# A change to a kernel

A Trainium2 kernel in raw Bass. Each change is traced through the code before it is run; then its result is given, and at the end why.

## The inputs

From the reference program:

~~~python
kernel_name = 'mk_macaron_d1_jaxref_r4_7463c1'
~~~

The reference program's inputs, by name, type and shape:

~~~text
L0_attn_x: float32 [4, 1024, 256]
L0_attn_Wq: float32 [256, 256]
L0_attn_bq: float32 [256]
L0_attn_Wk: float32 [256, 256]
L0_attn_bk: float32 [256]
L0_attn_Wv: float32 [256, 256]
L0_attn_bv: float32 [256]
L0_attn_Wo: float32 [256, 256]
L0_attn_bo: float32 [256]
L0_attn_J_attn: float32 [16, 16, 16]
L0_attn_lambda_attn: float32 []
L0_ffn_Wg: float32 [256, 8]
L0_ffn_W_in: float32 [8, 256, 1024]
L0_ffn_W_out: float32 [8, 512, 256]
~~~

## The kernel

This version passes the check below. Parts that the changes do not touch are left out, as marked.

~~~python
from contextlib import ExitStack
import concourse.bass as bass
from concourse import mybir
F32 = mybir.dt.float32
F32R = mybir.dt.float32r
BF16 = mybir.dt.bfloat16
I32 = mybir.dt.int32
ALU = mybir.AluOpType
ACT = mybir.ActivationFunctionType
AX = mybir.AxisListType
P = 128
BATCH, SEQ, D = 4, 1024, 256
TOK = BATCH * SEQ
NT = TOK // P
KD = D // P
EXP, TOPK, FF = 8, 2, 512
CAP = 1280
ST = CAP // P
# ... lines 19 to 25 stand in the diff
    def __init__(self, nc, ctx):
        self.nc, self.ctx = nc, ctx
# ... lines 28 to 33 left out
    def part(self, eng):
        eng.sem_inc(self.step_sem("parted"), 1)
    def sb(self, name, shape, dt=F32, ctx=None):
        return (ctx or self.ctx).enter_context(self.nc.sbuf_tensor(name, shape, dt))
    def ps(self, name, shape, ctx=None, dt=F32):
        return (ctx or self.ctx).enter_context(self.nc.psum_tensor(f"{name}_psum", shape, dt))
    def sems_again(self, prefix, names):
        if prefix not in self.kept:
            self.kept[prefix] = self.sems(prefix, names)
        return self.kept[prefix]
    def clear_again(self, eng):
        for sems in self.kept.values():
            for sem in sems:
                eng.sem_clear(sem)
    def sem(self, name):
        return self.ctx.enter_context(self.nc.semaphore(name))
    def sems(self, prefix, names):
        return [self.sem(f"{prefix}_{n}") for n in names.split()]
def chain(kit, eng, sem):
    def link(ins):
        kit.steps[sem] = kit.steps.get(sem, 0) + 1
        ins.then_inc(kit.step_sem(sem), 1)
        eng.wait_ge(kit.step_sem(sem), kit.steps[sem])
    return link
def loop_chain(kit, eng, sem, i, steps):
    start = kit.steps.get(sem, 0)
    def link(ins):
        link.done += 1
        ins.then_inc(kit.step_sem(sem), 1)
        eng.wait_ge(kit.step_sem(sem), i * steps + (start + link.done))
    link.done = 0
# ... lines 65 to 67 left out
    kit.steps[sem] = kit.steps.get(sem, 0) + trips * steps
def constants(kit):
    nc = kit.nc
    c = {
# ... lines 72 to 76 left out
        "rank_i": kit.sb("rank_i", [P, EXP], I32),
        "spots": kit.sb("spots", [P, P]),
# ... lines 79 to 84 stand in the diff
        "stats": kit.sb("stats", [P, NT, 6]),
    }
# ... lines 87 to 89 left out
GH = 4
NG = HEADS // GH
HP = 32
# ... lines 93 to 102 stand in the diff
    x_in = kit.sems("const_x_in", "0 1 2 3")
    rank_i = c["rank_i"]
    with nc.Block() as block:
        @block.sync
        def _(sp):
            xv = x_dram.rearrange("(t p) d -> p t d", p=P)
            for q in range(4):
                n = NT // 4
                sp.dma_start(c["x"][:, q * n * D:(q + 1) * n * D].rearrange("p (t d) -> p t d", d=D),
# ... lines 112 to 119 stand in the diff
            for q in range(4):
                dve.wait_ge(x_in[q], 16)
                with nc.vector.Fori(0, NT // 4 // 4) as i:
                    for u in range(4):
                        tile_stats(nc, c, i * 4 + (q * NT // 4 + u)).then_inc(stats_done, 1)
            dve.wait_ge(stats_done, NT)
        @block.gpsimd
        def _(pool):
# ... lines 128 to 140 left out
            link(nc.gpsimd.affine_select(out=c["before_tile"][:], in_=c["before_tile"][:], compare_op=ALU.is_ge, fill=0.0,
                                         base=-1, pattern=[[1, NK]], channel_multiplier=-1))
            link(nc.gpsimd.iota(c["spots_i"][:], pattern=[[1, P]], base=0, channel_multiplier=0))
# ... lines 144 to 150 stand in the diff
    link(nc.vector.tensor_scalar(mean, mean, 0.5, None, ALU.mult))
    link(nc.vector.tensor_tensor(a, me, mo, ALU.subtract))
    link(nc.vector.tensor_tensor(a, a, a, ALU.mult))
# ... lines 154 to 160 stand in the diff
    link(nc.vector.tensor_scalar(b, b, -0.5, 1.5, ALU.mult, ALU.add))
# ... lines 162 to 164 left out
def expert_weights(kit, ctx, r):
# ... lines 166 to 184 stand in the diff
    PIECES = 4
    N = NK // PIECES
    with ExitStack() as ctx:
        sb = lambda n, s, dt=F32: kit.sb(f"r{r}_{n}", s, dt, ctx)
        ps = lambda n, s: kit.ps(f"r{r}_{n}", s, ctx)
# ... lines 190 to 195 stand in the diff
        hot_bf = sb("hot_bf", [P, TOPK, NT, EXP], BF16)
        earlier = sb("earlier", [NK, NK, EXP], BF16)
        best, rk, slot, keep, column, within = (sb(n, [P, TOPK, NT]) for n in ("best", "rk", "slot", "keep", "column", "within"))
        slot_i, tile_i, within_i, number_i = (sb(n, [P, NK], I32) for n in ("slot_i", "tile_i", "within_i", "number_i"))
        number = sb("number", [P, NK])
        den, sums = sb("den", [P, U]), sb("sums", [P, NT])
# ... lines 202 to 233 stand in the diff
            def _(dve):
# ... lines 235 to 261 left out
                nc.vector.tensor_tensor(held["lo"][0][:], held["raw"][:], held["hi"][0][:].bitcast(F32),
                                        ALU.subtract).then_inc(w_rest, 1)
# ... lines 264 to 283 left out
                for z in range(PIECES):
# ... lines 285 to 289 left out
                    nc.vector.tensor_tensor(is_within[:, kts, :], c["spots"][:].unsqueeze(1).to_broadcast([P, N, P]),
                                            flat(within)[:, kts].unsqueeze(2).to_broadcast([P, N, P]), ALU.is_equal).then_inc(within_made, 1)
                    dve.wait_ge(is_made, z + 1)
                    if z >= 2:
# ... lines 294 to 315 stand in the diff
                nc.scalar.activation(rstd[:], tmp[2][:], ACT.Sqrt).then_inc(root_done, 1)
# ... lines 317 to 340 left out
            def _(pe):
# ... lines 342 to 348 left out
                def project(t):
                    pe.wait_ge(xnT_ready, t + 1)
                    for k in range(KD):
                        last = nc.tensor.matmul(lg[t // U][:, t % U, :], xnT[t % R][:, k, :], wg[:, k, :], start=(k == 0), stop=(k == KD - 1))
                    last.then_inc(logits_done, 1)
# ... lines 354 to 368 left out
                for kt in range(NK):
# ... lines 370 to 374 left out
                    if kt % N == N - 1:
# ... lines 376 to 412 stand in the diff
                body(i, 0, True)
# ... lines 414 to 416 left out
        with nc.Block() as block:
            @block.sync
            def _(sp):
                sp.sem_inc(w_rest, NW)
# ... lines 421 to 453 stand in the diff
                def slots_lo(e, ci):
                    c0, n = CHUNKS[ci]
# ... lines 456 to 458 left out
                def body(i, u, more):
                    e = i * 2 + u
                    def hidden(ci):
# ... lines 462 to 465 left out
                        for f in range(KF):
# ... lines 467 to 473 left out
                            dve.wait_ge(hid_done, m + 1 + HID0)
                            nc.vector.tensor_copy(h_hi[h][:, f, 0:n], hid[q][:, 0:n]).then_inc(h_hi_done, 1)
# ... lines 476 to 481 stand in the diff
                        nc.vector.tensor_tensor(w_lo[1 - u][:, a:b], w_raw[:, a:b], w_hi[1 - u][:, a:b].bitcast(F32),
# ... lines 483 to 488 stand in the diff
                    if more:
# ... lines 490 to 499 left out
            def _(act):
# ... lines 501 to 506 left out
                def body(i, u, more):
                    e = i * 2 + u
                    def gelu(ci):
                        n = CHUNKS[ci][1]
                        for f in range(KF):
# ... lines 512 to 514 left out
                            act.wait_ge(hid_done, m + 1)
# ... lines 516 to 527 stand in the diff
                            act.wait_ge(w_loaded, (e + 1) * 32)
                            act.wait_ge(o_done, e * ST + O0)
# ... lines 530 to 551 left out
            def _(pe):
                pe.sem_inc(s_lo_done, 1)
                pe.sem_inc(res_ready, RES0)
                def transposes(e, u, tile, ci):
                    c0, n = CHUNKS[ci]
                    if ci == 0:
                        pe.wait_ge(slots_in[u], (tile + 1) * 16 * ST)
# ... lines 559 to 565 stand in the diff
                    e = i * 2 + u
# ... lines 567 to 583 left out
                    def down(ci):
                        c0, n = CHUNKS[ci]
                        h = (u * NC + ci) % 2
# ... lines 587 to 593 stand in the diff
                                last = nc.tensor.matmul(o_ps[(u * ST + c0 // P + j) % 2][:, 0:D],
# ... lines 595 to 608 left out
                    down(2)
# ... lines 610 to 690 stand in the diff
    proj = {"w": w, "raw": sb("w_raw", [P, PROJ_W + KD * P]), "loads": 3 + 2 * KD + 2 + 1,
            "hi": sb("w_hi", [P, PROJ_W + KD * P], F32R), "lo": sb("w_lo", [P, PROJ_W + KD * P], F32R),
# ... lines 693 to 698 stand in the diff
    for m, name in enumerate(("WqT", "WkT", "WvT")):
# ... lines 700 to 708 left out
def load_group(eng, group, packs, v_dram, gi, sem):
    qp, kp, vg = group
    rows = packs.rearrange("n a (r j) c -> n (a r) (j c)", j=GH)[bass.ds(gi, 1), :, :]
    for t, to, at, n in ((qp, 0, 0, 4 * HD), (qp, 4 * HD, 0, 2 * HD), (kp, 0, 4 * HD, 2 * HD), (kp, 2 * HD, 4 * HD, 4 * HD)):
        eng.dma_start(t[to:to + n, :, :].rearrange("p j c -> p (j c)").bitcast(F32),
                      rows[:, at:at + n, :].rearrange("o p c -> (o p) c")).then_inc(sem, 16)
    eng.dma_start(vg[:].rearrange("p t h c -> p t (h c)"),
                  v_dram[bass.ds(gi, 1), :, :, :].rearrange("o t p c -> p (o t) c")).then_inc(sem, 16)
GROUP_LOADS = 5
# ... lines 718 to 724 stand in the diff
        sb = lambda n, s, dt=F32: kit.sb(f"q_{n}", s, dt, ctx)
        ps = lambda n, s: kit.ps(f"q_{n}", s, ctx)
        mean, rstd = sb("mean", [P, NT]), sb("rstd", [P, NT])
        tmp = [sb(f"tmp{i}", [P, NT]) for i in range(3)]
        w_hi, w_lo, bias, bv, lam = (proj[n] for n in ("hi", "lo", "bias", "bv", "lam"))
# ... lines 730 to 735 left out
        tp = ps("tp", [P, KD, QC])
# ... lines 737 to 745 stand in the diff
        jt = lambda a, g: a[:, PROJ_W + g * P:PROJ_W + (g + 1) * P]
# ... lines 747 to 758 stand in the diff
                    for half in range(2):
# ... lines 760 to 789 left out
            def _(pool):
                nc.gpsimd.memset(vals[:], 0.0).then_inc(v_ready, 1)
                pool.wait_ge(v_ready, 1)
                nc.gpsimd.memset(vals[:, :, :, HD:HD + 1], 1.0).then_inc(v_ready, 1)
                with nc.gpsimd.Fori(0, 2 * BATCH) as i:
                    for g in range(KD):
                        for n, (name, hi, lo) in enumerate((("q", Q_HI, Q_LO), ("k", K_HI, K_LO), ("tk", TK_HI, TK_LO))):
                            pool.wait_ge(hi_done, i * 10 + g * 5 + (1, 3, 4)[n])
                            nc.gpsimd.tensor_tensor(pack[g][:, lo, :], full[name][g][:], pack[g][:, hi, :].bitcast(F32),
                                                    ALU.subtract).then_inc(pool_lo, 1)
# ... lines 800 to 807 stand in the diff
                    for u in range(U):
# ... lines 809 to 836 left out
                def body(b, more):
                    for half in range(2):
# ... lines 839 to 849 left out
                        for u in range(U):
# ... lines 851 to 863 stand in the diff
                def body(b, more):
                    for half in range(2):
                        i = b * 2 + half
                        for g in range(KD):
                            if g == 1 and (more or half == 0):
                                x_high(i + 1, 1 - half)
                            for m in range(2):
# ... lines 871 to 878 left out
                                else:
                                    nc.scalar.activation(full["k"][g][:], y_ps[n % 2][:], ACT.Identity,
# ... lines 881 to 886 stand in the diff
            def _(pe):
                pe.wait_ge(proj["split"], 3)
# ... lines 889 to 918 left out
                def body(b, more):
                    for half in range(2):
                        i = b * 2 + half
                        go_on = more or half == 0
                        first_products(i, half)
                        if go_on:
                            transposes(i + 1)
                        q_or_k(i, half, 1, 0)
                        tangents(i, 0)
                        q_or_k(i, half, 1, 1)
                        tangents(i, 1)
                        for u in range(U):
                            values(i, half, u)
# ... lines 932 to 937 left out
EARLY = (BATCH - 1) * HEADS * 2
def of_heads(o_dram):
    return o_dram.rearrange("g (j r) (a c) -> (g j) r a c", j=GH, a=2)
def attend(kit, c, packs, v_dram, o_dram, inv_dram, bo_dram, group, group_in):
    nc, x = kit.nc, c["x"]
    GROUPS = BATCH * NG
    NB = 3
# ... lines 945 to 952 left out
    UNITS = [(0, 0), (3, 0), (1, 0), (4, 0), (2, 0), (5, 0), (4, 1), (6, 0), (5, 1), (7, 0), (6, 1), (7, 1)]
    NU = len(UNITS)
    with ExitStack() as ctx:
        sb = lambda n, s, dt=F32: kit.sb(f"a_{n}", s, dt, ctx)
# ... lines 957 to 966 left out
        sums = sb("sums", [EARLY, QC])
# ... lines 968 to 970 left out
        o_ps = ps("o", [P, QC])
# ... lines 972 to 976 left out
        stored = kit.sems("a_stored", "0 1")
# ... lines 978 to 981 left out
        SHARE = [2] * (NS * GH)
# ... lines 983 to 1036 left out
                def body(g, u):
                    for s in range(NS):
                        for z, (kt, col, q0, w, lead) in enumerate(on_diagonal(s)):
                            if z == 0:
                                pool.wait_ge(weighed, 2 + g * NS * GH + (s + 1) * GH)
                                kit.part(pool)
                            block_w = wts[(u * NS + s) % 2][:, :, col:col + P]
                            nc.gpsimd.affine_select(out=block_w, in_=block_w, compare_op=ALU.is_ge, fill=0.0, base=0,
                                                    pattern=[[0, GH], [1, P]], channel_multiplier=-1).then_inc(cleared, 1)
# ... lines 1046 to 1089 left out
                def store(g, ch):
                    act.wait_ge(o_taken, 1 + g * 2 + ch + 1)
                    nc.scalar.dma_start(o_dram.rearrange("g p c -> (g p) c")[bass.ds(g * P, P), ch * QC:(ch + 1) * QC],
                                        o_sb[ch][:]).then_inc(stored[ch], 16)
# ... lines 1094 to 1194 left out
def project_out(kit, c, o_dram, inv_dram, wo_dram):
    nc, x = kit.nc, c["x"]
    U = QC // P
    with ExitStack() as ctx:
        wo = kit.sb("p_wo", [P, KD, D], F32, ctx)
        sums = kit.sb("p_sums", [P, QC], F32, ctx)
        o, inv, mean = ([kit.sb(f"p_{n}{u}", [P, KD, QC], F32, ctx) for u in range(2)] for n in ("o", "inv", "mean"))
        NY = U
        y_ps = [kit.ps(f"p_y{u}", [P, QC], ctx) for u in range(NY)]
        wo_in, sums_in, inverted, inv_out, averaged, y_done, y_read, stats_done = kit.sems(
            "p", "wo_in sums_in inverted inv_out averaged y_done y_read stats_done")
# ... lines 1206 to 1216 left out
                def load(b, half):
                    sp.wait_ge(averaged, b * 2 + half + 1)
                    for k in range(KD):
                        heads = bass.ds(b * HEADS + k * HK, HK)
                        sp.dma_start(o[half][:, k, :], of_heads(o_dram)[heads, 0:HD, half, :]).then_inc(o_in[half], 16)
                        sp.dma_start(inv[half][:, k, :], inv_of[heads, half:half + 1, :]
                                     .to_broadcast([HK, HD, QC])).then_inc(o_in[half], 16)
# ... lines 1224 to 1251 left out
            def _(pool):
                pool.sem_inc(y_done, 2 * U)
                with nc.gpsimd.Fori(0, BATCH) as b:
                    for half in range(2):
                        pool.wait_ge(o_in[half], (b + 1) * NL * 16)
                        kit.part(pool)
                        pool.wait_ge(y_done, (b * 2 + half + 1) * U)
                        nc.gpsimd.tensor_tensor(mean[half][:], o[half][:], inv[half][:], ALU.mult).then_inc(averaged, 1)
# ... lines 1260 to 1274 left out
def program(nc, x, w, out):
# ... lines 1276 to 1310 stand in the diff
    import concourse.bacc as bacc
# ... lines 1312 to 1333 left out
~~~

## The check

Each version is built for the chip and then run in the instruction-level simulator with its race detector on. The run must end, and the outputs must be finite and agree with the reference within bounds. A version can fail by a data race, a semaphore race, a deadlock, NaN or inf, wrong values, a read of memory that it has not written, or a refusal by the build. The simulator fills memory that was never written with NaN and refuses most reads of bytes that still belong to an earlier tile. The race detector takes semaphore waits and drains, with what follows from them, as order. Queue order serves between TensorE's matmuls and transposes, except in the row-tile case below; on another engine it does not order a compute instruction's write after an earlier compute instruction's read, whatever the distance. It also counts as data races, when nothing orders them, two engines on one PSUM bank and 32-partition quadrant, reads included; two matmuls from different row tiles of one tiling mode into one bank and quadrant; and two Pool instructions in which different Q7 cores both read or both write the same 16 partitions, the cores being counted from each operand's start partition. A wait on an engine's compute instruction covers its earlier compute instructions. Most reads of SBUF or PSUM bytes last written under another tensor's name are refused, padding included.

## Change 1, to the kernel above

~~~diff
--- before.py
+++ after.py
@@ -19,7 +19,7 @@
 KF = FF // P
 NK = TOPK * NT
 SLOTS = EXP * ST
-NOWHERE = 1 << 20
+ROW = 264
 LN_EPS = 1e-5
 CHUNKS = [(0, 512), (512, 512), (1024, 256)]
 class Kit:
@@ -79,6 +79,8 @@
         "spots_i": kit.sb("spots_i", [P, P], I32),
         "lane": kit.sb("lane", [P, 1]),
         "lane_i": kit.sb("lane_i", [P, 1], I32),
+        "aside": kit.sb("aside", [P, SLOTS]),
+        "aside_i": kit.sb("aside_i", [P, SLOTS], I32),
         "before_tile": kit.sb("before_tile", [NK, NK]),
         "wg": kit.sb("wg", [P, KD, EXP]),
         "x": kit.sb("x_res", [P, NT * D]),
@@ -93,10 +95,9 @@
 PACK = 6 * HD
 KT = SEQ // P
 QC = 512
-ZEROS = TOPK * TOK // (8 * P)
 def tile_stats(nc, c, t):
     return nc.vector.bn_stats(c["stats"][:].rearrange("p t s -> p (t s)")[:, bass.ds(t * 6, 6)], c["x"][:, bass.ds(t * D, D)])
-def build_constants(kit, c, x_dram, wg_dram, ydram):
+def build_constants(kit, c, x_dram, wg_dram, sum_dram):
     nc = kit.nc
     stats_done, wg_in, blank_ready = kit.sems("const", "stats_done wg_in blank_ready")
     c["zeroed"] = kit.sem("zeroed")
@@ -112,8 +113,8 @@
                              xv[:, q * n:(q + 1) * n, :]).then_inc(x_in[q], 16)
             sp.dma_start(c["wg"][:], wg_dram.rearrange("(k p) e -> p k e", p=P)).then_inc(wg_in, 16)
             sp.wait_ge(blank_ready, 1)
-            for q in range(ZEROS):
-                sp.dma_start(ydram[q * 8 * P:(q + 1) * 8 * P, :].rearrange("(p j) c -> p (j c)", p=P), c["blank"][:]).then_inc(c["zeroed"], 16)
+            for q in range(2):
+                sp.dma_start(sum_dram[TOK + q * CAP // 2:TOK + (q + 1) * CAP // 2, :].rearrange("(p j) c -> p (j c)", p=P), c["blank"][:]).then_inc(c["zeroed"], 16)
             sp.wait_ge(wg_in, 16)
         @block.vector
         def _(dve):
@@ -144,7 +145,9 @@
             link(nc.gpsimd.tensor_copy(c["spots"][:], c["spots_i"][:]))
             link(nc.gpsimd.iota(c["lane_i"][:], pattern=[[0, 1]], base=0, channel_multiplier=1))
             link(nc.gpsimd.tensor_copy(c["lane"][:], c["lane_i"][:]))
-def rstd_of(nc, link, mean, rstd, stats, tmp, root_ready, act_ready):
+            link(nc.gpsimd.iota(c["aside_i"][:].rearrange("p (e j) -> p e j", e=EXP), pattern=[[0, EXP], [P, ST]], base=TOK + P, channel_multiplier=1))
+            link(nc.gpsimd.tensor_copy(c["aside"][:], c["aside_i"][:]))
+def rstd_of(nc, link, mean, rstd, stats, tmp, root_ready, act_ready, done=1):
     me, qe, mo, qo = stats[:, :, 1], stats[:, :, 2], stats[:, :, 4], stats[:, :, 5]
     a, b, ve = tmp
     link(nc.vector.tensor_tensor(mean, me, mo, ALU.add))
@@ -154,7 +157,7 @@
     link(nc.vector.tensor_tensor(b, qe, qo, ALU.add))
     link(nc.vector.tensor_scalar(b, b, 1.0 / D, LN_EPS, ALU.mult, ALU.add))
     nc.vector.scalar_tensor_tensor(ve, a, 0.25, b, ALU.mult, ALU.add).then_inc(root_ready, 1)
-    nc.vector.wait_ge(act_ready, 1)
+    nc.vector.wait_ge(act_ready, done)
     link(nc.vector.reciprocal(a, rstd))
     link(nc.vector.tensor_tensor(b, a, a, ALU.mult))
     link(nc.vector.tensor_tensor(b, b, ve, ALU.mult))
@@ -166,19 +169,20 @@
     sb = lambda n, dt=F32: kit.sb(f"e{r}_{n}", [P, NIN + NOUT], dt, ctx)
     whole = lambda n: kit.sb(f"e{r}_{n}", [P, SLOTS], I32, ctx)
     return {"raw": sb("w_raw"), "hi": [sb(f"w_hi{u}", F32R) for u in range(2)], "lo": [sb(f"w_lo{u}", F32R) for u in range(2)],
-            "token": whole("token"), "y_row": whole("y_row"),
-            "slots": [kit.sb(f"e{r}_slots{u}", [P, ST * D], F32, ctx) for u in range(2)],
+            "token": whole("token"), "sum_row": whole("sum_row"),
+            "choice": [kit.sb(f"e{r}_choice{k}", [P, SLOTS], F32, ctx) for k in range(TOPK)],
+            "slots": [kit.sb(f"e{r}_slots{u}", [P, ST * ROW], F32, ctx) for u in range(2)],
             "slots_in": kit.sems(f"e{r}_slots_in", "0 1")}
 def gather_slots(pool, held, xn_dram, e, j):
     at = e * ST + j
-    pool.indirect_dma_start(held["slots"][e % 2][:, j * D:(j + 1) * D], None, xn_dram,
+    pool.indirect_dma_start(held["slots"][e % 2][:, j * ROW:(j + 1) * ROW], None, xn_dram,
                             bass.IndirectOffsetOnAxis(ap=held["token"][:, at:at + 1], axis=0)).then_inc(held["slots_in"][e % 2], 16)
 def load_weights(eng, weights, w_in_dram, w_out_dram, e, sem):
     eng.dma_start(weights["raw"][:, 0:NIN].rearrange("p (k f) -> p k f", k=KD),
                   w_in_dram.rearrange("e (k p) f -> p (e k) f", p=P)[:, bass.ds(e * KD, KD), :]).then_inc(sem, 16)
     eng.dma_start(weights["raw"][:, NIN:].rearrange("p (k d) -> p k d", k=KF),
                   w_out_dram.rearrange("e (k p) d -> p (e k) d", p=P)[:, bass.ds(e * KF, KF), :]).then_inc(sem, 16)
-def route(kit, c, r, w_in_dram, w_out_dram, xn_dram, gates, held):
+def route(kit, c, r, w_in_dram, w_out_dram, xn_dram, sum_dram, held):
     nc, x, wg = kit.nc, c["x"], c["wg"]
     CH, R, AHEAD = 2, 4, 2
     U = NT // CH
@@ -190,6 +194,7 @@
         mean, rstd = sb("mean", [P, NT]), sb("rstd", [P, NT])
         tmp = [sb(f"tmp{i}", [P, NT]) for i in range(3)]
         xn = sb("xn", [P, NT * D])
+        gates = sb("gates", [P, NT, ROW - D])
         xnT = [sb(f"xnT{u}", [P, KD, P]) for u in range(R)]
         prob, pick = sb("prob", [P, U, EXP]), sb("pick", [P, U, EXP])
         hot, spot = (sb(n, [P, TOPK, NT, EXP]) for n in ("hot", "spot"))
@@ -202,32 +207,38 @@
         is_within = sb("is_within", [P, NK, P], BF16)
         is_column = [sb(f"is_column{u}", [P, N, SLOTS], BF16) for u in range(2)]
         valued = [sb(f"valued{u}", [P, N, 2 * SLOTS], BF16) for u in range(2)]
-        row, none, second = sb("row", [P, SLOTS]), sb("none", [P, SLOTS]), sb("second", [P, SLOTS])
+        row, none = sb("row", [P, SLOTS]), sb("none", [P, SLOTS])
         tp = [ps(f"tp{u}", [P, 512]) for u in range(R)]
         lg_ps = [ps(f"lg{i}", [P, 512]) for i in range(CH)]
         rank_ps, list_ps = ps("rank", [P, 512]), ps("list", [P, 512])
         lg = [a[:, 0:U * EXP].rearrange("p (t e) -> p t e", e=EXP) for a in lg_ps]
         listed_ps, per_tile = list_ps[:, 0:2 * SLOTS], list_ps[0:NK, 2 * SLOTS:2 * SLOTS + EXP]
         (root_ready, root_done, normed, tposed, xnT_ready, logits_done, centred, powered, hot_ready, tiles_counted,
-         tiles_added, ranked, numbered, is_made, lane_made, within_made, column_made, piece_read, listed, list_ready, rows_out, w_loaded, w_split, w_rest) = kit.sems_again(
+         tiles_added, ranked, numbered, is_made, lane_made, within_made, column_made, piece_read, listed, list_ready, rows_out, gates_clear, gates_ready, gates_out, sums_out, w_loaded, w_split, w_rest) = kit.sems_again(
             "route", "root_ready root_done normed tposed xnT_ready logits_done centred powered hot_ready tiles_counted "
-            "tiles_added ranked numbered is_made lane_made within_made column_made piece_read listed list_ready rows_out w_loaded w_split w_rest")
+            "tiles_added ranked numbered is_made lane_made within_made column_made piece_read listed list_ready rows_out gates_clear gates_ready gates_out sums_out w_loaded w_split w_rest")
         with nc.Block() as block:
             @block.sync
             def _(sp):
                 load_weights(nc.sync, held, w_in_dram, w_out_dram, 0, w_loaded)
                 for q in range(NT // 4):
                     sp.wait_ge(normed, (q + 1) * 4)
-                    sp.dma_start(xn_dram.rearrange("(t p) d -> p t d", p=P)[:, q * 4:(q + 1) * 4, :],
+                    sp.dma_start(xn_dram.rearrange("(t p) d -> p t d", p=P)[:, q * 4:(q + 1) * 4, 0:D],
                                  xn[:, q * 4 * D:(q + 1) * 4 * D].rearrange("p (t d) -> p t d", d=D)).then_inc(rows_out, 16)
-                sp.wait_ge(c["zeroed"], 16 * ZEROS)
+                sp.dma_start(sum_dram[0:TOK, :].rearrange("(t p) d -> p t d", p=P), x[:].rearrange("p (t d) -> p t d", d=D)).then_inc(sums_out, 16)
+                sp.wait_ge(gates_ready, TOPK)
+                sp.dma_start(xn_dram.rearrange("(t p) d -> p t d", p=P)[:, :, D:], gates[:]).then_inc(gates_out, 16)
+                sp.wait_ge(c["zeroed"], 2 * 16)
+                sp.wait_ge(sums_out, 16)
             @block.gpsimd
             def _(pool):
                 link = chain(kit, pool, "pool_step")
+                nc.gpsimd.memset(gates[:], 0.0).then_inc(gates_clear, 1)
                 link(nc.gpsimd.iota(number_i[:], pattern=[[1, NK]], base=1, channel_multiplier=0))
                 nc.gpsimd.tensor_copy(number[:], number_i[:]).then_inc(numbered, 1)
                 pool.wait_ge(rows_out, 16 * (NT // 4))
-                pool.wait_ge(list_ready, 2)
+                pool.wait_ge(gates_out, 16)
+                pool.wait_ge(list_ready, 1)
                 for j in range(ST):
                     gather_slots(nc.gpsimd, held, xn_dram, 0, j)
             @block.vector
@@ -294,22 +305,27 @@
                         dve.wait_ge(piece_read, z - 1)
                     nc.vector.tensor_tensor(valued[z % 2][:, :, SLOTS:], is_column[z % 2][:],
                                             number[:, kts].unsqueeze(2).to_broadcast([P, N, SLOTS]), ALU.mult).then_inc(column_made, 1)
+                    if z == 0:
+                        link(nc.vector.tensor_tensor(best[:], best[:], keep[:], ALU.mult))
+                        link(nc.vector.tensor_tensor(sums[:], best[:, 0, :], best[:, 1, :], ALU.add))
+                        link(nc.vector.tensor_scalar(sums[:], sums[:], 1e-9, None, ALU.max))
+                        link(nc.vector.reciprocal(sums[:], sums[:]))
+                        link(nc.vector.tensor_scalar(sums[:], sums[:], 0.5, None, ALU.mult))
+                        dve.wait_ge(gates_clear, 1)
+                        for k in range(TOPK):
+                            nc.vector.tensor_tensor(gates[:, :, k], best[:, k, :], sums[:], ALU.mult).then_inc(gates_ready, 1)
                 dve.wait_ge(listed, 1)
                 lane, tile = listed_ps[:, 0:SLOTS], listed_ps[:, SLOTS:]
-                link(nc.vector.tensor_scalar(none[:], tile, 0.0, float(NOWHERE), ALU.is_equal, ALU.mult))
-                link(nc.vector.tensor_scalar(second[:], tile, float(NT + 1), -float(TOK), ALU.is_ge, ALU.mult))
+                first, second = (a[:] for a in held["choice"])
+                link(nc.vector.tensor_scalar(second, tile, float(NT + 1), None, ALU.is_ge))
                 link(nc.vector.tensor_scalar(row[:], tile, float(P), -float(P), ALU.mult, ALU.add))
                 link(nc.vector.tensor_tensor(row[:], row[:], lane, ALU.add))
-                link(nc.vector.tensor_tensor(second[:], second[:], row[:], ALU.add))
-                nc.vector.tensor_scalar(held["token"][:], second[:], 0.0, None, ALU.max).then_inc(list_ready, 1)
-                nc.vector.tensor_tensor(held["y_row"][:], row[:], none[:], ALU.add).then_inc(list_ready, 1)
-                link(nc.vector.tensor_tensor(best[:], best[:], keep[:], ALU.mult))
-                link(nc.vector.tensor_tensor(sums[:], best[:, 0, :], best[:, 1, :], ALU.add))
-                link(nc.vector.tensor_scalar(sums[:], sums[:], 1e-9, None, ALU.max))
-                link(nc.vector.reciprocal(sums[:], sums[:]))
-                link(nc.vector.tensor_scalar(sums[:], sums[:], 0.5, None, ALU.mult))
-                for k in range(TOPK):
-                    link(nc.vector.tensor_tensor(gates[:, k, :], best[:, k, :], sums[:], ALU.mult))
+                link(nc.vector.scalar_tensor_tensor(row[:], second, -float(TOK), row[:], ALU.mult, ALU.add))
+                nc.vector.tensor_scalar(held["token"][:], row[:], 0.0, None, ALU.max).then_inc(list_ready, 1)
+                link(nc.vector.tensor_scalar(none[:], tile, 0.0, None, ALU.is_equal))
+                link(nc.vector.tensor_tensor(none[:], none[:], c["aside"][:], ALU.mult))
+                link(nc.vector.tensor_tensor(held["sum_row"][:], row[:], none[:], ALU.add))
+                link(nc.vector.tensor_scalar(first, second, -1.0, 1.0, ALU.mult, ALU.add))
             @block.scalar
             def _(act):
                 act.wait_ge(root_ready, 1)
@@ -376,37 +392,34 @@
                         last.then_inc(piece_read, 1)
                 pe.wait_ge(piece_read, PIECES)
                 pe.sem_inc(listed, 1)
-def experts(kit, c, r, w_in_dram, w_out_dram, xn_dram, ydram, spare, held):
+def experts(kit, c, r, w_in_dram, w_out_dram, xn_dram, sum_dram, held, out_dram):
     nc = kit.nc
     with ExitStack() as ctx:
         sb = lambda n, s, dt=F32: kit.sb(f"e{r}_{n}", s, dt, ctx)
         ps = lambda n, s: kit.ps(f"e{r}_{n}", s, ctx)
         w_raw, w_hi, w_lo = held["raw"], held["hi"], held["lo"]
-        slots, slots_in, y_row = held["slots"], held["slots_in"], held["y_row"]
+        slots, slots_in, sum_row = held["slots"], held["slots_in"], held["sum_row"]
         s_hi, s_lo = sb("s_hi", [P, KD, CAP], F32R), sb("s_lo", [P, KD, CAP], F32R)
         act_a = [sb(f"act_a{u}", [P, 512]) for u in range(2)]
         hid = [sb(f"hid{u}", [P, 512]) for u in range(2)]
         h_hi = [sb(f"h_hi{u}", [P, KF, 512], F32R) for u in range(2)]
         h_lo = [sb(f"h_lo{u}", [P, KF, 512], F32R) for u in range(2)]
-        res = [sb(f"res{u}", [P, D]) for u in range(4)]
+        res = [sb(f"res{j}", [P, D]) for j in range(ST)]
+        by_choice = [sb(f"by_choice{k}", [P, ST]) for k in range(TOPK)]
+        gate = [sb(f"gate{u}", [P, ST]) for u in range(2)]
         tp = ps("tp", [P, KD, 512])
         a_ps = [ps(f"a{u}", [P, 512]) for u in range(2)]
         g_ps = [ps(f"g{u}", [P, 512]) for u in range(2)]
         o_ps = [ps(f"o{u}", [P, 512]) for u in range(2)]
         (w_loaded, w_split, w_rest, s_tposed, s_hi_done, s_lo_done, a_done, g_done, gelu_done, hid_done,
-         h_hi_done, h_lo_done, o_done, res_ready) = kit.sems_again(
+         h_hi_done, h_lo_done, o_done, res_ready, res_free, gate_parts, gate_ready, copied) = kit.sems_again(
             "experts", "w_loaded w_split w_rest s_tposed s_hi_done s_lo_done a_done g_done gelu_done hid_done "
-            "h_hi_done h_lo_done o_done res_ready")
-        y_sent = kit.sems(f"e{r}_y_sent", "0 1 2 3")
+            "h_hi_done h_lo_done o_done res_ready res_free gate_parts gate_ready copied")
+        added = kit.sem(f"e{r}_added")
         NC, NW = len(CHUNKS), len(W_PARTS)
         w_in_at = lambda w, k, f: w[:, k * 2 * FF + f * P:k * 2 * FF + (f + 1) * P]
         w_out_at = lambda w, k: w[:, NIN + k * D:NIN + (k + 1) * D]
-        HID0, O0, RES0, Y0 = 2, 2 * ST, 2, 16
-        RB = len(res)
-        sent_in = lambda q, n: len([m for m in range(n) if m % RB == q])
-        BODY = 2 * ST
-        SENT = sent_in(0, BODY) * 16
-        assert all(sent_in(q, BODY) * 16 == SENT for q in range(RB))
+        HID0, O0, RES0 = 2, 2 * ST, 2 * ST
         m_ = lambda u, ci, f: (u * NC + ci) * KF + f
         def in_turn(eng, body):
             with eng.Fori(0, EXP // 2 - 1) as i:
@@ -421,33 +434,33 @@
                 for e in range(1, EXP):
                     sp.wait_ge(w_rest, e * NW)
                     load_weights(nc.sync, held, w_in_dram, w_out_dram, e, w_loaded)
+                if out_dram is not None:
+                    sp.wait_ge(added, EXP * ST * 16)
+                    sp.dma_start(out_dram.rearrange("(p r) d -> p (r d)", p=P), sum_dram[0:TOK, :].rearrange("(p r) d -> p (r d)", p=P)).then_inc(copied, 16)
+                    sp.wait_ge(copied, 16)
             @block.gpsimd
             def _(pool):
-                last_row = nc.gpsimd.to_reg(TOPK * TOK - 1)
-                link = chain(kit, pool, "pool_step")
-                for q in range(RB):
-                    link(nc.gpsimd.memset(res[q][:], 0.0))
-                for q in range(RB):
-                    nc.gpsimd.dma_start(spare[q], res[q][:, 0:16]).then_inc(y_sent[q], Y0)
+                last_row = nc.gpsimd.to_reg(TOK + CAP - 1)
                 def send(e, ci):
                     c0, n = CHUNKS[ci]
                     for j in range(c0 // P, (c0 + n) // P):
                         pool.wait_ge(res_ready, e * ST + j + 1 + RES0)
                         kit.part(pool)
-                        b = e % 2 * ST + j
                         at = e * ST + j
-                        nc.gpsimd.indirect_dma_start(ydram, bass.IndirectOffsetOnAxis(ap=y_row[:, at:at + 1], axis=0), res[b % RB][:], None,
-                                                     bounds_check=last_row, oob_is_err=False).then_inc(y_sent[b % RB], 16)
+                        nc.gpsimd.indirect_dma_start(sum_dram, bass.IndirectOffsetOnAxis(ap=sum_row[:, at:at + 1], axis=0), res[j][:], None,
+                                                     bounds_check=last_row, oob_is_err=True, compute_op=ALU.add).then_inc(added, 16)
                 for e in range(EXP):
                     if e + 1 < EXP:
                         if e:
                             pool.wait_ge(s_tposed, e * NC)
                         for j in range(ST):
                             gather_slots(nc.gpsimd, held, xn_dram, e + 1, j)
+                    if e:
+                        pool.wait_ge(added, e * ST * 16)
+                    pool.sem_inc(res_free, 1)
                     for ci in range(NC):
                         send(e, ci)
-                for q in range(RB):
-                    pool.wait_ge(y_sent[q], Y0 + EXP // 2 * SENT)
+                pool.wait_ge(added, EXP * ST * 16)
             @block.vector
             def _(dve):
                 dve.sem_inc(o_done, O0)
@@ -476,6 +489,14 @@
                             dve.wait_ge(h_hi_done, m + 1)
                             nc.vector.tensor_tensor(h_lo[h][:, f, 0:n], hid[q][:, 0:n],
                                                     h_hi[h][:, f, 0:n].bitcast(F32), ALU.subtract).then_inc(h_lo_done, 1)
+                    def gates(e, u, tile):
+                        dve.wait_ge(slots_in[u], (tile + 1) * 16 * ST)
+                        for k in range(TOPK):
+                            nc.vector.tensor_tensor(by_choice[k][:], slots[u][:].rearrange("p (j w) -> p j w", w=ROW)[:, :, D + k],
+                                                    held["choice"][k][:, bass.ds(e * ST, ST)], ALU.mult).then_inc(gate_parts, 1)
+                        dve.wait_ge(gate_parts, (e + 1) * TOPK)
+                        dve.wait_ge(res_ready, (e + 1) * ST)
+                        nc.vector.tensor_tensor(gate[u][:], by_choice[0][:], by_choice[1][:], ALU.add).then_inc(gate_ready, 1)
                     def weights_rest(z):
                         a, b = W_PARTS[z]
                         dve.wait_ge(w_split, e * NW + z + 1)
@@ -483,6 +504,7 @@
                                                 ALU.subtract).then_inc(w_rest, 1)
                     hidden(0)
                     slots_lo(e, 2)
+                    gates(e, u, i)
                     if more:
                         weights_rest(0)
                     hidden(1)
@@ -516,12 +538,13 @@
                             nc.scalar.activation(act_a[q][:, 0:n], a_ps[q][:, 0:n], ACT.Gelu).then_inc(gelu_done, 1)
                     def results(ci):
                         c0, n = CHUNKS[ci]
+                        if ci == 0:
+                            act.wait_ge(res_free, e + 1)
+                            act.wait_ge(gate_ready, e + 1)
                         for j in range(c0 // P, (c0 + n) // P):
                             m = e * ST + j
                             act.wait_ge(o_done, m + 1 + O0)
-                            b = u * ST + j
-                            act.wait_ge(y_sent[b % RB], Y0 + SENT * i + b // RB * 16)
-                            nc.scalar.copy(res[b % RB][:], o_ps[(u * ST + j) % 2][:, 0:D]).then_inc(res_ready, 1)
+                            nc.scalar.activation(res[j][:], o_ps[(u * ST + j) % 2][:, 0:D], ACT.Copy, scale=gate[u][:, j:j + 1]).then_inc(res_ready, 1)
                     def weights_high(z):
                         a, b = W_PARTS[z]
                         if z == 0:
@@ -559,7 +582,7 @@
                     pe.wait_ge(s_lo_done, e * NC + ci + 1)
                     for j in range(n // P):
                         for k in range(KD):
-                            at = (c0 // P + j) * D + k * P
+                            at = (c0 // P + j) * ROW + k * P
                             last = nc.tensor.transpose(tp[:, k, j * P:(j + 1) * P], slots[u][:, at:at + P], c["ident"][:])
                     last.then_inc(s_tposed, 1)
                 def body(i, u, more):
@@ -587,7 +610,7 @@
                         pe.wait_ge(h_lo_done, e * NC * KF + (ci + 1) * KF + HID0)
                         for j in range(n // P):
                             m = e * ST + c0 // P + j
-                            pe.wait_ge(res_ready, m + 1)
+                            pe.wait_ge(res_ready, m + 1 + RES0 - 2)
                             terms = [(w, s, k) for k in range(KF)
                                      for w, s in ((w_hi[u], h_hi[h]), (w_lo[u], h_hi[h]), (w_hi[u], h_lo[h]))]
                             for z, (w, s, k) in enumerate(terms):
@@ -610,81 +633,6 @@
                 transposes(0, 0, 0, 0)
                 transposes(0, 0, 0, 1)
                 in_turn(nc.tensor, body)
-def combine(kit, c, r, ydram, gates, out_dram, proj=None):
-    nc, x = kit.nc, c["x"]
-    U, NB = 4, 4
-    with ExitStack() as ctx:
-        y = [kit.sb(f"c{r}_y{u}", [P, TOPK, U, D], F32, ctx) for u in range(NB)]
-        scaled, first, mixed, stored, stats_done = kit.sems_again("combine", "scaled first mixed stored stats_done")
-        y_in = kit.sems_again("combine_y_in", "0 1 2 3")
-        gate = lambda k, t: gates[:].rearrange("p k t -> p (k t)")[:, bass.ds(t + k * NT, 1)]
-        with nc.Block() as block:
-            @block.sync
-            def _(sp):
-                yv = ydram.rearrange("(k t p) d -> p k t d", k=TOPK, p=P)
-                def load(s, u):
-                    for k in range(TOPK):
-                        sp.dma_start(y[u][:, k, :, :], yv[:, k, bass.ds(s * U, U), :]).then_inc(y_in[u], 16)
-                def store(s):
-                    if out_dram is not None:
-                        sp.dma_start(out_dram.rearrange("(t p) d -> p t d", p=P)[:, bass.ds(s * U, U), :],
-                                     x[:].rearrange("p (t d) -> p t d", d=D)[:, bass.ds(s * U, U), :]).then_inc(stored, 16)
-                for u in range(NB):
-                    load(u, u)
-                if proj is not None:
-                    load_projections(sp, proj)
-                with nc.sync.Fori(0, NT // U // NB - 1) as i:
-                    for u in range(NB):
-                        s = i * NB + u
-                        sp.wait_ge(mixed, (s + 1) * U)
-                        load(s + NB, u)
-                        store(s)
-                for s in range(NT // U - NB, NT // U):
-                    sp.wait_ge(mixed, (s + 1) * U)
-                    store(s)
-                if out_dram is not None:
-                    sp.wait_ge(stored, NT // U * 16)
-            @block.gpsimd
-            def _(pool):
-                with nc.gpsimd.Fori(0, NT // U // NB) as i:
-                    for u in range(NB):
-                        s = i * NB + u
-                        pool.wait_ge(scaled, (s + 1) * U)
-                        kit.part(pool)
-                        xs = x[:, bass.ds(s * (U * D), U * D)]
-                        nc.gpsimd.tensor_tensor(xs, xs, y[u][:, 0, :, :].rearrange("p t d -> p (t d)"), ALU.add).then_inc(first, 1)
-            @block.vector
-            def _(dve):
-                with nc.vector.Fori(0, NT // U // NB) as i:
-                    for u in range(NB):
-                        s = i * NB + u
-                        dve.wait_ge(y_in[u], (i + 1) * 16 * TOPK)
-                        dve.wait_ge(first, s + 1)
-                        for v in range(U):
-                            t = s * U + v
-                            xt = x[:, bass.ds(t * D, D)]
-                            nc.vector.scalar_tensor_tensor(xt, y[u][:, 1, v, :], gate(1, t), xt, ALU.mult, ALU.add).then_inc(mixed, 1)
-                        if out_dram is None:
-                            dve.wait_ge(mixed, (s + 1) * U)
-                            for v in range(U):
-                                tile_stats(nc, c, s * U + v).then_inc(stats_done, 1)
-                if out_dram is None:
-                    dve.wait_ge(stats_done, NT)
-                if proj is not None:
-                    dve.wait_ge(proj["split"], 1)
-                    nc.vector.tensor_tensor(proj["lo"][:], proj["raw"][:], proj["hi"][:].bitcast(F32), ALU.subtract).then_inc(proj["split"], 1)
-                    nc.vector.tensor_scalar(proj["bias"][:, 2, :], proj["bias"][:, 0, :], 0.25, None, ALU.mult).then_inc(proj["split"], 1)
-            @block.scalar
-            def _(act):
-                with nc.scalar.Fori(0, NT // U // NB) as i:
-                    for u in range(NB):
-                        s = i * NB + u
-                        act.wait_ge(y_in[u], (i + 1) * 16 * TOPK)
-                        for v in range(U):
-                            nc.scalar.activation(y[u][:, 0, v, :], y[u][:, 0, v, :], ACT.Copy, scale=gate(0, s * U + v)).then_inc(scaled, 1)
-                if proj is not None:
-                    act.wait_ge(proj["in"], proj["loads"] * 16)
-                    nc.scalar.copy(proj["hi"][:], proj["raw"][:]).then_inc(proj["split"], 1)
 PROJ_W = 3 * KD * D
 def projections(kit, ctx, w):
     sb = lambda n, s, dt=F32: kit.sb(f"q_{n}", s, dt, ctx)
@@ -693,6 +641,7 @@
             "bias": sb("bias", [P, 3, KD]),
             "bv": sb("bv", [P, D]), "lam": sb("lam", [P, 1])}
     proj["in"], proj["split"] = kit.sems("q", "w_in w_split")
+    proj["x_in"] = kit.sems("q_x_in", "0 1 2 3")
     return proj
 def load_projections(eng, proj):
     w, loaded = proj["w"], proj["in"]
@@ -718,7 +667,7 @@
 def group_tiles(kit, ctx, u):
     return (kit.sb(f"a_qp{u}", [PACK + 1, GH, SEQ], F32R, ctx), kit.sb(f"a_kp{u}", [PACK + 1, GH, SEQ], F32R, ctx),
             kit.sb(f"a_vg{u}", [P, KT, GH, HP], F32, ctx))
-def project(kit, c, proj, packs, v_dram, group, group_in):
+def project(kit, c, proj, sum_dram, packs, v_dram, group, group_in):
     nc, x = kit.nc, c["x"]
     U = QC // P
     with ExitStack() as ctx:
@@ -737,9 +686,9 @@
         y_ps = [ps(f"y{u}", [P, QC]) for u in range(2)]
         t_ps = [ps(f"t{u}", [P, QC]) for u in range(KD)]
         v_ps = [ps(f"v{u}", [P, QC]) for u in range(2)]
-        (v_ready, root_ready, root_done, normed, tposed, x_hi_done, x_lo_done,
+        (stats_done, v_ready, root_ready, root_done, normed, tposed, x_hi_done, x_lo_done,
          y_done, full_done, hi_done, lo_done, tq_rest, t_done, t_read, v_done, v_read, v_out, pool_lo) = kit.sems(
-            "q", "v_ready root_ready root_done normed tposed x_hi_done x_lo_done "
+            "q", "stats_done v_ready root_ready root_done normed tposed x_hi_done x_lo_done "
             "y_done full_done hi_done lo_done tq_rest t_done t_read v_done v_read v_out pool_lo")
         q_out, k_out = kit.sems("q_q_out", "0 1"), kit.sems("q_k_out", "0 1")
         wt = lambda a, m, k, e0, n: a[:, (m * KD + k) * D + e0:(m * KD + k) * D + e0 + n]
@@ -747,12 +696,22 @@
         Q_HI, T_HI, Q_LO, T_LO, K_HI, TK_HI, K_LO, TK_LO = range(8)
         HALF, OUTS = GH * HD, 2 * 16
         def in_turn(eng, body):
-            with eng.Fori(0, BATCH - 1) as b:
+            body(0, True)
+            with eng.Fori(1, BATCH - 1) as b:
                 body(b, True)
             body(BATCH - 1, False)
+        BT = NT // BATCH
         with nc.Block() as block:
             @block.sync
             def _(sp):
+                rows = lambda a: a.rearrange("p (t d) -> p t d", d=D)
+                def reload(b):
+                    sp.dma_start(rows(x[:])[:, b * BT:(b + 1) * BT, :],
+                                 sum_dram[b * SEQ:(b + 1) * SEQ, :].rearrange("(t p) d -> p t d", p=P)).then_inc(proj["x_in"][b], 16)
+                reload(0)
+                load_projections(sp, proj)
+                for b in range(1, BATCH):
+                    reload(b)
                 for sem, n in ((pool_lo, 6), (tq_rest, 2), (lo_done, 2), (t_read, 2), (full_done, 8), (v_out, 16)) + tuple((out, OUTS) for out in q_out + k_out):
                     sp.sem_inc(sem, n)
                 def body(b):
@@ -800,8 +759,14 @@
             @block.vector
             def _(dve):
                 link = chain(kit, dve, "dve_step")
-                rstd_of(nc, link, mean[:], rstd[:], c["stats"], [a[:] for a in tmp], root_ready, root_done)
-                dve.wait_ge(v_ready, 2)
+                def statistics(b0, b1, done):
+                    for b in range(b0, b1):
+                        dve.wait_ge(proj["x_in"][b], 16)
+                        for t in range(b * BT, (b + 1) * BT):
+                            tile_stats(nc, c, t).then_inc(stats_done, 1)
+                    dve.wait_ge(stats_done, b1 * BT)
+                    ts = slice(b0 * BT, b1 * BT)
+                    rstd_of(nc, link, mean[:, ts], rstd[:, ts], c["stats"][:, ts, :], [a[:, ts] for a in tmp], root_ready, root_done, done)
                 dve.sem_inc(tposed, 1)
                 def norm(i):
                     dve.wait_ge(tposed, i + 1)
@@ -851,13 +816,22 @@
                             dve.wait_ge(v_done, i * U + u + 1)
                             nc.vector.tensor_tensor(vals[:, u, :, 0:HD], v_ps[u % 2][:, 0:D].rearrange("p (h c) -> p h c", c=HD),
                                                     bv[:].rearrange("p (h c) -> p h c", c=HD), ALU.add).then_inc(v_read, 1)
+                        if type(b) is int and b == 0 and half == 0:
+                            statistics(1, BATCH, 2)
+                statistics(0, 1, 1)
                 norm(0)
+                dve.wait_ge(proj["split"], 1)
+                nc.vector.tensor_tensor(proj["lo"][:], proj["raw"][:], proj["hi"][:].bitcast(F32), ALU.subtract).then_inc(proj["split"], 1)
+                nc.vector.tensor_scalar(proj["bias"][:, 2, :], proj["bias"][:, 0, :], 0.25, None, ALU.mult).then_inc(proj["split"], 1)
                 x_rest(0, 0)
+                dve.wait_ge(v_ready, 2)
                 in_turn(nc.vector, body)
             @block.scalar
             def _(act):
-                act.wait_ge(root_ready, 1)
-                nc.scalar.activation(rstd[:], tmp[2][:], ACT.Sqrt).then_inc(root_done, 1)
+                def roots(b0, b1, done):
+                    act.wait_ge(root_ready, done)
+                    ts = slice(b0 * BT, b1 * BT)
+                    nc.scalar.activation(rstd[:, ts], tmp[2][:, ts], ACT.Sqrt).then_inc(root_done, 1)
                 def x_high(i, half):
                     act.wait_ge(tposed, i + 2)
                     nc.scalar.copy(x_hi[half][:], tp[:]).then_inc(x_hi_done, 1)
@@ -881,6 +855,11 @@
                                                          bias=bias[:, 1, g:g + 1]).then_inc(full_done, 1)
                                 nc.scalar.activation(full[names[1]][g][:], y_ps[n % 2][:], ACT.Tanh,
                                                      bias=bias[:, m, g:g + 1]).then_inc(full_done, 1)
+                        if type(b) is int and b == 0 and half == 0:
+                            roots(1, BATCH, 2)
+                roots(0, 1, 1)
+                act.wait_ge(proj["in"], proj["loads"] * 16)
+                nc.scalar.copy(proj["hi"][:], proj["raw"][:]).then_inc(proj["split"], 1)
                 x_high(0, 0)
                 in_turn(nc.scalar, body)
             @block.tensor
@@ -1276,35 +1255,31 @@
     with ExitStack() as ctx:
         kit = Kit(nc, ctx)
         c = constants(kit)
-        gates = kit.sb("gates", [P, TOPK, NT])
         scratch = lambda name, shape: nc.dram_tensor(name, shape, F32, kind="Internal").ap()
-        xn_dram = scratch("normalized", (TOK, D))
-        ydram = scratch("choice_rows", (TOPK * TOK, D))
-        spare = scratch("spare", (4, P, 16))
+        xn_dram = scratch("normalized", (TOK, ROW))
+        sum_dram = scratch("sums", (TOK + CAP, D))
         packs = scratch("packs", (BATCH * NG, 8, GH * HD, SEQ))
         v_dram = scratch("values", (BATCH * NG, KT, P, GH * HP))
         o_dram = scratch("attended", (BATCH * NG, P, SEQ))
         inv_dram = scratch("inverse_sums", (P, QC))
-        def mixture(r):
+        def mixture(r, out_dram):
             with ExitStack() as both:
                 held = expert_weights(kit, both, r)
-                route(kit, c, r, w["W_in"], w["W_out"], xn_dram, gates, held)
-                experts(kit, c, r, w["W_in"], w["W_out"], xn_dram, ydram, spare, held)
+                route(kit, c, r, w["W_in"], w["W_out"], xn_dram, sum_dram, held)
+                experts(kit, c, r, w["W_in"], w["W_out"], xn_dram, sum_dram, held, out_dram)
         with ExitStack() as first:
-            c["blank"] = kit.sb("blank", [P, 8 * D], F32, first)
-            build_constants(kit, c, x, w["Wg"], ydram)
-            mixture(0)
+            c["blank"] = kit.sb("blank", [P, ST // 2 * D], F32, first)
+            build_constants(kit, c, x, w["Wg"], sum_dram)
+            mixture(0, None)
         with ExitStack() as attention:
             group = group_tiles(kit, attention, 0)
             group_in = kit.sem("a_loaded_0")
             with ExitStack() as projecting:
                 proj = projections(kit, projecting, w)
-                combine(kit, c, 0, ydram, gates, None, proj)
-                project(kit, c, proj, packs, v_dram, group, group_in)
+                project(kit, c, proj, sum_dram, packs, v_dram, group, group_in)
             attend(kit, c, packs, v_dram, o_dram, inv_dram, w["bo"], group, group_in)
         project_out(kit, c, o_dram, inv_dram, w["WoT"])
-        mixture(1)
-        combine(kit, c, 1, ydram, gates, out)
+        mixture(1, out)
 _NAMES = ["Wg", "W_in", "W_out", "WqT", "WkT", "WvT", "WoT", "bq", "bk", "bv", "bo", "J", "lam"]
 def kernel(**inputs):
     import numpy as np
~~~

### Trace

1. Hunks in order.
- Constants: `NOWHERE` goes, `ROW = 264` comes; new SBUF `aside`, `aside_i` [128, 80]; `ZEROS` goes.
- `build_constants`: two DMAs of `blank` into `sum_dram` rows 4096 to 5375, semaphore `zeroed`; Pool iota and copy fill `aside`.
- `rstd_of`: wait value `done` on `act_ready`.
- `expert_weights`, `gather_slots`: `sum_row`, `choice[0..1]`; `slots` become [128, 10*264].
- `route`: local `gates` [128, 32, 8]; semaphores `gates_clear gates_ready gates_out sums_out`; SP copies `x` to `sum_dram` and `gates` to `xn_dram` columns 256 to 263; gate arithmetic moves to `z == 0`; list arithmetic rewritten.
- `experts`: `res` has 10 tiles; `by_choice`, `gate`; `added`, `res_free`, `gate_parts`, `gate_ready`, `copied`; `RES0 = 20`; the scatter accumulates into `sum_dram`; final copy to `out_dram`; transpose offset uses `ROW`; PE wait on `res_ready` shifts.
- `combine` removed.
- `projections`, `project`: `x_in`, `stats_done`; first batch peeled; reload of `x`; statistics, roots and weight split move in.
- `program`: new scratch shapes and calls.

2. Constants: TOK 4096, NT 32, ST 10, NK 64, SLOTS 80, NC 3. `sum_dram` has `TOK + CAP` = 5376 rows and `last_row` = 5375. Zeroing: `TOK + q * CAP // 2` gives 4096 to 4735 and 4736 to 5375, 640 rows each, 5 rows per partition, 1280 floats, equal to `blank` [128, 5*256]. The wait `2 * 16` matches two DMAs.

3. The list arithmetic. `number` comes from `iota(... base=1)`, so `tile` is 1 to 64 for a filled slot, and `none` tests `tile == 0` for an empty one. `row = tile*128 - 128 + lane`, then `second * -TOK` is added. Tile 1, lane 5 gives 5; tile 33, lane 5 gives 4101 - 4096 = 5; tile 64, lane 127 gives 8191 - 4096 = 4095. Filled slots stay inside rows 0 to 4095.

4. Empty slots. With tile 0, `row = -128 + lane`. The matmuls that fill `listed_ps` are left out; the clamp `max(row, 0)` on `token` fits a listed lane of 0, so `row` is -128. `aside` has `base=TOK + P`, pattern `[[0, EXP], [P, ST]]`, channel multiplier 1: 4224 + 128j + p. Is the sum within the bounds check, which now has `oob_is_err=True`? `sum_row` = 4096 + 128j + p: j=0, p=0 gives 4096; j=5, p=64 gives 4800; j=9, p=127 gives 5375, exactly `last_row`. The extra `P` in the base cancels the -128. All these rows are zeroed in step 2.

5. Accumulating scatters. The Trainium skill, "DMA: Bandwidth & Descriptors", warns that repeated indices in one scatter lose additions, and that an accumulate beside another access of the same bytes loses a write unless the earlier DMA's semaphore is awaited. Within one expert a token appears once, as top-2 names two distinct experts (the selection lines are left out), and spare rows differ by j and p. Ten DMAs of one expert therefore touch disjoint rows at run time. Across experts: `if e: pool.wait_ge(added, e * ST * 16)` waits 160 for e=1, 640 for e=4, 1120 for e=7, each the full total issued so far, so no partial count meets it. Does the detector take an indirect destination as the whole tensor? The passing scatter into `ydram` also had several in flight, but as plain writes; for accumulates the Trainium skill does not say. This remains a possible race report.

6. `sum_dram` before the adds: SP ends `route` with `wait_ge(c["zeroed"], 32)` and `wait_ge(sums_out, 16)`, and `experts` is a later block. In round 1 the spare rows hold finite sums from round 0. An empty slot gathers token 0, whose row is fully written, so the values are finite. Final copy: `wait_ge(added, 1280)` equals 80 scatters times 16.

7. `gates` in `route`. Pool memset raises `gates_clear`; DVE waits before writing columns 0 and 1, with `gates_ready` reaching 2; SP waits for 2, and Pool waits `gates_out` 16 and `rows_out` 128 before gathering 264-wide rows. Columns 2 to 7 carry the memset zeros. The two `xn_dram` writes cover disjoint columns; each run of 8 floats is contiguous, 4096 descriptors. Is there a cycle? DVE at `z == 0` needs only `gates_clear`, the first Pool instruction. The writers of `best` and `keep` are left out, ahead of the `z` loop.

8. DVE neighbours after `listed`. `row` is linked at each write. The `token` write reads `row` unlinked, and nothing writes `row` later. `list_ready` now has one increment and Pool waits for 1. `none` is linked three times over; `first` is linked last, so `choice` and `sum_row` are complete when DVE leaves the block.

9. `gates(e, u, tile)` in `experts`. `slots_in[u]` wait (i+1)*160: e=0 gives 160, e=7 (i=3, u=1) gives 640. Can the gather for e+2 overwrite `slots[u]` while `by_choice` reads it? That gather stands at the head of Pool iteration e+1, after `send(e, *)`, which waits `res_ready` up to e*10+30; ACT's results wait `gate_ready >= e+1`, which follows the `gate_parts` wait. That chain closes it. Rewriting `by_choice` at e+1 against the add at e: `hidden(1)` and `hidden(2)` lie between, each with `dve.wait_ge(h_hi_done, m + 1)` on a later DVE copy, which covers the add.

10. `gate[u]` against ACT's reads. The wait is `res_ready >= (e+1)*10`; the seed is 20 from `pe.sem_inc(res_ready, RES0)`. For e=0 and 1 the seed meets 10 and 20; e=2 needs 30, all ten results of expert 0, the last readers of `gate[0]`; e=7 needs 80, through expert 5. The e=0 wait of 10 is met by the single seed of 20. PE waits m+19: m=0 is met by the seed, m=2 needs 21, result 0, freeing `o_ps[0]`; this equals the old offset of two.

11. `res[j]` reuse: ACT waits `res_free >= e+1`, raised by Pool after the `added` wait. Cycle test: Pool iteration e first waits `s_tposed >= 3e`, the transposes of expert e-1, which need nothing from iteration e. Sends of e-1 need `res_free` e, already given. ACT blocked in `results(0)` waits on gates(e), placed early in the DVE body after `slots_lo(e, 2)`; the ACT order lines are left out. No cycle shows.

12. Space: `res` grows 6 KiB, `slots` 640 bytes, `choice` and `aside` 1280 bytes, `blank` shrinks 3 KiB. Visible `experts` tiles: weights 5 x 12 KiB, `x` 32, `slots` 20.6, `s_hi/s_lo` 20, `h_hi/h_lo` 32, `act_a`/`hid` 8, `res` 10, `blank` 5: about 188 KiB, under the roughly 208 KiB that the Trainium skill, "SBUF — State Buffer", gives as usable.

13. `project`. Removed waits of `combine` are replaced: `x_in[b]` before `tile_stats`, `stats_done` 8 then 32, `root_ready`/`root_done` 1 then 2, `split` 1, 2, 3 against PE's wait for 3. `rstd_of` slices are disjoint: tiles 0 to 7, 8 to 31. `norm(0)` follows the last linked write. `norm(1)` lies in batch 0; `norm(2)`, issued in half 1, follows `statistics(1, BATCH, 2)`. Cycle test: ACT's `roots(1, ...)` closes its half 0 and needs `root_ready` 2, which DVE gives after its own half 0; that depends on ACT work earlier in half 0. `bv` is covered through `split` 1 after `proj["in"]`. `Fori(1, 3)` runs b=1, 2. `v_ready` 2 still precedes the `vals` writes.

14. Weighing. No certain fault appears. The riskiest new access is the accumulating scatter into `sum_dram`, closed across experts by `pool.wait_ge(added, e * ST * 16)` and within an expert by disjoint rows; a race report there is the likeliest alternative, then an edge in the left-out ACT order. The forecast is a pass.

Verdict before the run: it passes the check (chance of passing: 62 in 100).

### Result

The version passed the check. It also gave the right result on a Trainium2 chip.

## Why change 1 passed

A near version produced NaN or inf:

~~~text
NonfiniteError: normalized has 1792 nan elements, 5.147058823529411% of the runs that the gather moves
~~~

From that version to this one (the hunks that bear on the fault; one other is left out):

~~~diff
--- before.py
+++ after.py
@@ -20,5 +20,5 @@
 NK = TOPK * NT
 SLOTS = EXP * ST
-ROW = 272
+ROW = 264
 LN_EPS = 1e-5
 CHUNKS = [(0, 512), (512, 512), (1024, 256)]
@@ -195,5 +195,5 @@
         tmp = [sb(f"tmp{i}", [P, NT]) for i in range(3)]
         xn = sb("xn", [P, NT * D])
-        gates = sb("gates", [P, NT, TOPK])
+        gates = sb("gates", [P, NT, ROW - D])
         xnT = [sb(f"xnT{u}", [P, KD, P]) for u in range(R)]
         prob, pick = sb("prob", [P, U, EXP]), sb("pick", [P, U, EXP])
@@ -228,5 +228,5 @@
                 sp.dma_start(sum_dram[0:TOK, :].rearrange("(t p) d -> p t d", p=P), x[:].rearrange("p (t d) -> p t d", d=D)).then_inc(sums_out, 16)
                 sp.wait_ge(gates_ready, TOPK)
-                sp.dma_start(xn_dram.rearrange("(t p) d -> p t d", p=P)[:, :, D:D + TOPK], gates[:]).then_inc(gates_out, 16)
+                sp.dma_start(xn_dram.rearrange("(t p) d -> p t d", p=P)[:, :, D:], gates[:]).then_inc(gates_out, 16)
                 sp.wait_ge(c["zeroed"], 2 * 16)
                 sp.wait_ge(sums_out, 16)
@@ -234,4 +234,5 @@
             def _(pool):
                 link = chain(kit, pool, "pool_step")
+                nc.gpsimd.memset(gates[:], 0.0).then_inc(gates_clear, 1)
                 link(nc.gpsimd.iota(number_i[:], pattern=[[1, NK]], base=1, channel_multiplier=0))
                 nc.gpsimd.tensor_copy(number[:], number_i[:]).then_inc(numbered, 1)
@@ -311,4 +312,5 @@
                         link(nc.vector.reciprocal(sums[:], sums[:]))
                         link(nc.vector.tensor_scalar(sums[:], sums[:], 0.5, None, ALU.mult))
+                        dve.wait_ge(gates_clear, 1)
                         for k in range(TOPK):
                             nc.vector.tensor_tensor(gates[:, :, k], best[:, k, :], sums[:], ALU.mult).then_inc(gates_ready, 1)
~~~

`gather_slots` now moves whole rows of `xn_dram` (`normalized`), `ROW` floats each, so every column of a row must be written before the gather. With `ROW = 264` two writers cover the row. The `0:D` stores write columns 0 to 255, and the store to `[:, :, D:]` writes columns 256 to 263 from `gates`, shaped `[P, NT, ROW - D]`. VectorE fills only columns 0 and 1 of `gates`. The other six come from `nc.gpsimd.memset(gates[:], 0.0)`. `dve.wait_ge(gates_clear, 1)` orders that memset before the gate writes, and through `gates_ready` before the store. Pool waits on `rows_out` and `gates_out` before gathering.

The near version had `ROW = 272` and stored only `D:D + TOPK`, which left 272 − 258 = 14 columns per row unwritten. One gather of 128 rows moves 128 × 14 = 1792 such elements, and 14/272 is 5.147%, both as the message says. The rule is the check's: unwritten memory holds NaN, and the message shows that a gather moving it is refused. The printed readers of `slots` (the transposes and columns `D + k`) never use that padding, so on a chip it would likely do no harm (not run).

The trace in hindsight. Step 7 decided it: "Columns 2 to 7 carry the memset zeros", ordered by `gates_clear` and `gates_out`. The pass settles step 5's doubt: the ten accumulating scatters of one expert drew no race report. It also settles the cycle doubts of steps 11 and 13, and the 188 KiB of step 12 fitted. Steps 4 (listed lane 0 for empty slots), 5 (distinct top-2 experts), 7 (writers of `best` and `keep`), 11 and 13 (ACT and DVE order) rested on left-out lines. Step 14 ranked the scatter as the riskiest access, while the near version broke on row padding.

To carry over. When a DRAM row is widened and then gathered whole, add up the columns its writers cover against the new row width, padding included. Also check that the SBUF tile feeding the padding is filled, and ordered, before it is stored.
